# A change to a kernel

A Trainium2 kernel in raw Bass. Each change is traced through the code before it is run; then its result is given, and at the end why.

## The inputs

From the reference program:

~~~python
kernel_name = 'mk_adj_ffn_d2_adj_r2_1c24be'
~~~

The reference program's inputs, by name, type and shape:

~~~text
x: float32 [4096, 128]
adj: float32 [4096, 4096]
L0_gnn_W_in1: float32 [128, 256]
L0_gnn_b_in1: float32 [256]
L0_gnn_W_out1: float32 [256, 256]
L0_gnn_b_out1: float32 [256]
L0_gnn_W_self1: float32 [128, 256]
L0_gnn_b_self1: float32 [256]
L0_gnn_g1: float32 [256]
L0_gnn_be1: float32 [256]
L0_gnn_W_in2: float32 [256, 128]
L0_gnn_b_in2: float32 [128]
L0_gnn_W_out2: float32 [128, 128]
L0_gnn_b_out2: float32 [128]
L0_gnn_W_self2: float32 [256, 128]
L0_gnn_b_self2: float32 [128]
L0_gnn_g2: float32 [128]
L0_gnn_be2: float32 [128]
L0_ffn_gate_w: float32 [128, 8]
L0_ffn_gate_b: float32 [8]
L0_ffn_w1: float32 [8, 128, 512]
L0_ffn_b1: float32 [8, 512]
L0_ffn_w2: float32 [8, 512, 128]
L0_ffn_b2: float32 [8, 128]
L1_gnn_W: float32 [128]
L1_ffn_route_id: int32 [64]
L1_ffn_Wi: float32 [256, 128]
L1_ffn_bi: float32 [256]
L1_ffn_Wr: float32 [2, 16, 256, 256]
L1_ffn_br: float32 [2, 16, 256]
L1_ffn_Ws: float32 [2, 1, 256, 256]
L1_ffn_bs: float32 [2, 1, 256]
L1_ffn_Wo: float32 [128, 256]
L1_ffn_bo: float32 [128]
~~~

## The kernel

This version passes the check below. Parts that the changes do not touch are left out, as marked.

~~~python
from contextlib import ExitStack
import concourse.bass as bass
from concourse import mybir
F32 = mybir.dt.float32
BF16 = mybir.dt.bfloat16
I8 = mybir.dt.int8
I32 = mybir.dt.int32
U32 = mybir.dt.uint32
ALU = mybir.AluOpType
ACT = mybir.ActivationFunctionType
AX = mybir.AxisListType
ds = bass.ds
P = 128
N = 4096
D = 128
DH = 256
NT = N // P
BT = 4
BW = BT * P
NB = N // BW
HT = NT // 2
HALF = HT * BW
QT = NT // 4
QUART = QT * BW
E1 = 8
F1 = 512
FK = F1 // P
CAP = -(-5 * N // (4 * E1))
# ... lines 29 to 33 left out
XPARTS = tuple((t, t + BT) for t in range(0, NT, BT))
# ... lines 35 to 40 left out
SB = BW // SEG
KH = DH // P
L2 = 2
SH = SB // 2
# ... lines 45 to 47 left out
ROWS2 = [t for q in ORDER2 for t in range(q * QT, (q + 1) * QT)]
# ... lines 49 to 59 left out
def build(nc, A, out):
    ctx = ExitStack()
    with ctx:
# ... lines 63 to 66 left out
        def sem(name):
            return ctx.enter_context(nc.semaphore(name))
        thr_d = nc.dram_tensor("thr_d", [NB, BW], F32).ap()
        disp_d = nc.dram_tensor("disp_d", [E1 * CAP, ROW], F32).ap()
# ... lines 71 to 73 left out
        S = sb("S", [P, NT * D])
        U = sb("U", [P, NT * D])
        R = sb("R", [P, NT * D])
# ... lines 77 to 87 left out
        wgate = sb("wgate", [P, E1])
        rb = sb("rb", [P, NT])
        ne = sb("ne", [P, NT])
# ... lines 91 to 99 left out
        rstd = small[:, 40:48]
# ... lines 101 to 103 left out
        WORK = 24 * 256 + 88
        work = sb("work", [P, WORK])
        def part(at, n):
            return work[:, at:at + n]
        pA, thr, aT = [part(BW * i, BW) for i in range(3)]
        hT = [part(BW * i, BW) for i in (3, 4)]
        own = part(5 * BW, BW)
        z1 = part(6 * BW, BT * DH)
        h1T = part(8 * BW, KH * BW)
        junk = part(10 * BW, CW // 4).bitcast(I8)
        turned_sums = part(11 * BW, BW)
        p2T, xb, o2, hnT, msk = [part(BW * i, BW) for i in range(5)]
        thr2 = [part(BW * (5 + i), BW) for i in range(2)]
        rows = part(7 * BW, BT * ROW)
        at = 7 * BW + BT * ROW
        g2, be2 = part(at, D), part(at + D, D)
        at += 2 * D
        lg, ex, sc, cw, w8, ends, gbc, shift = [part(at + 32 * i, 32) for i in range(8)]
        at += 256
        lmax, esum, slot_f, tok, over, limit = [part(at + 4 * i, 4) for i in range(6)]
        at += 24
        off, placed, gsum = [part(at + E1 * i, E1) for i in range(3)]
        at += 3 * E1
        idx = part(at, BT).bitcast(U32)
        at += 4
# ... lines 129 to 135 stand in the diff
        early = 7 * BW - (F1 + FK * D + D + FK)
        assert early >= at + F1 + FK * D and early >= 4 * BW
        e_w1 = [part(early, F1), part(at, F1)]
        e_w2 = [part(early + F1, FK * D), part(at + F1, FK * D)]
        at = 7 * BW
        e_b2 = [part(early + F1 + FK * D, D), part(at, D)]
        e_b1 = [part(early + F1 + FK * D + D, FK), part(at + D, FK)]
        at += D + FK
        e_idx = [part(at + 8 * i, CT).bitcast(U32) for i in range(2)]
        at += 16
        e_xT = U[:, 0:CAP]
        e_hm = U[:, CAP:(1 + FK) * CAP]
# ... lines 148 to 151 left out
        w_i = part(at, DH)
        at += DH
        w_o = part(at, KH * D)
        at += KH * D
        b_o = part(at, D)
        at += D
        b_i = part(at, KH)
        b_r = part(at + KH, L2 * KH * E2)
        at += KH + L2 * KH * E2
        b_s = part(at, L2 * KH)
        w_g = part(at + L2 * KH, 1)
        at += L2 * KH + 1
        route_sb = part(at, N // SEG)[0:1].bitcast(I32)
        assert at + N // SEG <= WORK
        F2_INPUTS = [(w_i, "WiT"), (w_o, "WoT"), (b_o, "bo_bc"), (b_i, "bi"), (b_r, "br"), (b_s, "bs"),
                     (w_g, "gnn_W"), (route_sb[:, :], "route")]
        oT, x3_even, hn3, hT3, ob = [part(BW * i, BW) for i in range(5)]
        x3_odd = part(at + N // SEG, BW)
        assert at + N // SEG + BW <= WORK
        def x3_of(k):
            return (x3_even, x3_odd)[k % 2]
        h_b = part(5 * BW, KH * BW)
        h_a = U[:, 0:KH * BW]
# ... lines 175 to 182 left out
        NQ = NT // 2
# ... lines 184 to 189 left out
        at = 4 * NQ * HC
# ... lines 191 to 193 left out
        at = KH * BW + 2 * BW
        S4 = [form_buffer(U[:, at + QP * SW * i:at + QP * SW * (i + 1)]) for i in range(2)]
# ... lines 196 to 212 left out
        def turned(k, g, pair, m):
            if k == NB:
                return (T, PA)[g % 2][m][:, pair * P:(pair + 1) * P]
            return T[g % 2][:, (pair * KH + m) * P:(pair * KH + m + 1) * P]
        h_last = ring[1][0][:, 0:KH * BW]
        b_last = small[:, 48:48 + L2 * KH * SB].rearrange("p (lm s) -> p lm s", lm=L2 * KH, s=SB)
        raw = [U[:, KH * BW + BW * i:KH * BW + BW * (i + 1)] for i in range(2)]
        mv3 = e_rows[0][:, 0:2 * NT]
        rstd3, nm3, ve3 = [e_rows[0][:, NT * i:NT * (i + 1)] for i in range(2, 5)]
        def tiles(ap, n=BT, w=D):
            return ap.rearrange("p (t d) -> p t d", t=n, d=w)
# ... lines 224 to 226 left out
        fill = U[:, 0:10 * ROW]
# ... lines 228 to 242 left out
        zeros = U[:, 10 * ROW:10 * ROW + BW]
# ... lines 244 to 246 left out
        mv0, rstd0, ve0, st0 = z1[:, 0:2 * NT], z1[:, 2 * NT:3 * NT], z1[:, 3 * NT:4 * NT], z1[:, 4 * NT:10 * NT]
# ... lines 248 to 250 left out
        SR = pb("SR", [P, BW])
        SM = pb("SM", [P, BW])
        T = [pb(f"T{i}", [P, BW]) for i in range(2)]
        O = [pb(f"O{i}", [P, BW]) for i in range(2)]
        HB = [PA[0], PA[1], SR, SM]
        LB = [SR, SM, O[0], O[1]]
        YB = [O[0], O[1], T[0]]
        def parts_of(e):
            return EPARTS if e < E1 - 1 else LPARTS
# ... lines 260 to 296 left out
        s_thr2 = [sem(f"s_thr2{i}") for i in range(2)]
        s_clean2 = sem("s_clean2")
        s_quart2 = sem("s_quart2")
        s_agg2 = sem("s_agg2")
        s_p2 = sem("s_p2")
        s_t2 = sem("s_t2")
        s_t2u = sem("s_t2u")
        s_mv2 = sem("s_mv2")
        s_shift = sem("s_shift")
        s_rows = sem("s_rows")
        s_rstd2 = sem("s_rstd2")
        s_xb = sem("s_xb")
        s_x1 = sem("s_x1")
# ... lines 310 to 315 stand in the diff
        s_oh = sem("s_oh")
        s_cum = sem("s_cum")
        s_idx = sem("s_idx")
        s_sc = sem("s_sc")
        s_rin = [sem(f"s_rin{i}") for i in range(2)]
        s_tags = sem("s_tags")
        s_ein = [sem(f"s_ein{i}") for i in range(2)]
        s_xTp = sem("s_xTp")
        s_xT = sem("s_xT")
        s_h1 = sem("s_h1")
        s_hm = sem("s_hm")
# ... lines 327 to 376 left out
        def peeled(eng, step, drain):
            for k in range(NB):
                step(k, k % 2, k // 2, k > 0, k < NB - 1)
# ... lines 380 to 387 left out
        def alone(eng):
            eng.sem_inc(ticks[eng], 1)
        adjc, adjT = A["adj_cols"], A["adjT_cols"]
        x_t = A["x"].rearrange("(t p) d -> p t d", p=P)
# ... lines 392 to 394 left out
        def store_half(eng, h):
            n = BT // 2
            at = (NB - 1) * BT + h * n
            eng.dma_start(out_t[:, at:at + n, :], tiles(ob[:, h * n * D:(h + 1) * n * D], n)).then_inc(s_last[h], 16)
        block = ctx.enter_context(nc.Block())
        @block.sync
        def _(sp):
            def load_x(c):
                lo, hi = XPARTS[c]
                sp.dma_start(S[:, lo * D:hi * D], A["x_cols"][:, lo * D:hi * D]).then_inc(s_xin[c], 16)
# ... lines 405 to 415 left out
            for dst, name in WEIGHTS:
                sp.dma_start(dst, A[name]).then_inc(s_wts, 16)
# ... lines 418 to 424 left out
            def empty_buffers(k, q):
# ... lines 426 to 428 left out
                if k == 3:
                    n = E1 * CAP // 4
# ... lines 431 to 441 left out
            def block_inputs(j, slot):
                sp.wait_ge(s_clean2, j - 1)
                alone(sp)
                sp.dma_start(thr2[slot][:, :], thr_d[ds(j, 1), :].to_broadcast([P, BW])).then_inc(s_thr2[slot], 16)
            def load_xb(j):
                sp.wait_ge(s_x1, j + 1)
                alone(sp)
                sp.dma_start(tiles(xb), x_t[:, ds(j * BT, BT), :]).then_inc(s_xb, 16)
            def tail_inputs():
                sp.wait_ge(s_u2u, 2 * NB)
                sp.wait_ge(s_own, NB)
# ... lines 453 to 458 stand in the diff
                    if n < 3:
                        sp.wait_ge(s_quart2, (j - 2) * 3 + n + 1)
                    else:
                        sp.wait_ge(s_agg2, j - 1)
                    alone(sp)
                    load_quarter(sp, adjc, j, slot, q)
                    if n == 1:
                        if j == 2:
                            tail_inputs()
                        load_xb(j - 2)
# ... lines 469 to 472 left out
            for n, q in enumerate(ORDER2):
                if n < 3:
                    sp.wait_ge(s_quart2, (NB - 2) * 3 + n + 1)
                else:
                    sp.wait_ge(s_agg2, NB - 1)
                load_quarter(sp, adjT, 0, 1, q)
            load_xb(NB - 1)
            def load_weights(e, par):
                sp.dma_start(e_w1[par], A["w1"][ds(e, 1)].rearrange("o p f -> (o p) f")).then_inc(s_ein[par], 16)
                sp.dma_start(e_w2[par], A["w2"][ds(e, 1)].rearrange("o p f -> (o p) f")).then_inc(s_ein[par], 16)
                sp.dma_start(e_b1[par], A["b1"][ds(e, 1)].rearrange("o p f -> (o p) f")).then_inc(s_ein[par], 16)
# ... lines 484 to 491 stand in the diff
                    sp.wait_ge(s_agg2, NB)
                at = q % 2 * QUART
                sp.dma_start(ring[0][q // 2][:, at:at + QUART], A["Wr"][q // 2, :, at:at + QUART]).then_inc(s_ring[0][q], 16)
            sp.wait_ge(s_sc, 16 * NT)
            def load_rows(e, par):
                sp.dma_start(tiles(e_rows[par], CT, ROW), disp_t[:, ds(e * CT, CT), :]).then_inc(s_rin[par], 16)
            load_rows(0, 0)
            load_rows(1, 1)
            load_weights(1, 1)
            for dst, name in F2_INPUTS:
                sp.dma_start(dst, A[name]).then_inc(s_wts3, 16)
            for e in range(2, E1):
# ... lines 504 to 509 left out
                load_weights(e, e % 2)
# ... lines 511 to 514 left out
            for par in range(2):
                sp.wait_ge(s_sc2[par], 16 * CT * E1 // 2)
            for c, (lo, hi) in enumerate(CHUNKS):
                sp.dma_start(tiles(R[:, lo * D:hi * D], hi - lo), y_t[:, lo:hi, :]).then_inc(s_yin[c], 16)
# ... lines 519 to 563 left out
        def _(act):
            def check(k, q):
# ... lines 566 to 573 left out
                for col in range(q * NC // 2, (q + 1) * NC // 2):
                    src = ring[slot][col // NC][:, col % NC * CW:(col % NC + 1) * CW]
                    act.drain()
                    last = nc.scalar.activation(junk, src, ACT.Gelu, scale=GELU_SCALE, accum_out=csum[slot][:, col:col + 1])
                if q == 3:
                    last.then_inc(s_cnt, 1)
            def evac_hT(k):
                act.wait_ge(s_hTp, k + 1)
                nc.scalar.copy(hT[k % 2], T[0][:, :]).then_inc(s_hT, 1)
            def normalise(k):
                act.wait_ge(s_rstd, k + 1)
                alone(act)
                for t in range(BT):
                    zt = z1[:, t * DH:(t + 1) * DH]
                    last = nc.scalar.activation(zt, zt, ACT.Identity, bias=nm[:, t:t + 1], scale=rstd[:, t:t + 1])
                last.then_inc(s_z, 1)
            def relu_h1(k):
# ... lines 591 to 593 left out
                for f in range(KH):
                    last = nc.scalar.activation(h1T[:, f * BW:(f + 1) * BW], T[f][:, :], ACT.Relu,
# ... lines 596 to 603 left out
                check(k, 0)
                check(k, 1)
                normalise(k - 1)
                relu_h1(k - 1)
                check(k, 2)
                check(k, 3)
            normalise(NB - 1)
            relu_h1(NB - 1)
            def step2(k, slot, rnd, prev, nxt):
                if not prev:
                    return
# ... lines 615 to 622 stand in the diff
                        at = (NB - 1) * BW + t * D
                        last = nc.scalar.activation(rows[:, t * ROW:t * ROW + D], S[:, at:at + D], ACT.Identity,
                                                    bias=placed[:, BT + t:BT + t + 1], scale=rstd[:, t:t + 1])
                    last.then_inc(s_rows, 1)
                act.wait_ge(s_l2, k)
                nc.scalar.activation(ex, lg, ACT.Exp).then_inc(s_ex, 1)
            peeled(act, step2, lambda k: step2(k, 0, 0, True, False))
            def expert(e, par):
                act.wait_ge(s_xTp, e + 1)
                nc.scalar.copy(e_xT[:, 0:BW], T[0][:, :])
                nc.scalar.copy(e_xT[:, BW:CAP], T[1][:, 0:CAP - BW]).then_inc(s_xT, 1)
                act.wait_ge(s_ein[par], (e // 2 + 1) * 64)
                if e == E1 - 1:
# ... lines 636 to 647 left out
            for e in range(E1):
# ... lines 649 to 659 left out
            def last_inputs():
                for h in range(2):
                    act.wait_ge(s_hn3p, NB + h)
                    nc.scalar.copy(hT3[:, h * HW:(h + 1) * HW], T[h][:, h * HW:(h + 1) * HW]).then_inc(s_hT3, 1)
# ... lines 664 to 674 left out
            def scaled_sum(k):
                act.wait_ge(s_agg3, k)
                act.wait_ge(s_oTt, k)
                nc.scalar.activation(oT, PA[1][:, :], ACT.Copy, scale=w_g[:, 0:1]).then_inc(s_oT, 1)
            def step3(k, slot, rnd, prev, nxt):
                if not prev:
                    for s in range(SB):
                        e = act.value_load(route_sb[0:1, ds((NB - 1) * SB + s, 1)], min_val=0, max_val=E2 - 1)
                        last = nc.scalar.copy(b_last[:, :, s:s + 1], b_r.rearrange("p (lm e) -> p lm e", lm=L2 * KH, e=E2)[:, :, ds(e, 1)])
# ... lines 684 to 691 left out
                nc.scalar.copy(hT3, T[1][:, :]).then_inc(s_hT3, 1)
# ... lines 693 to 696 left out
                for n in range(L2 * SB):
                    l, s = n // SB, n % SB
                    dst = (h_b, h_a)[l]
                    if n == SB and k in SPLIT:
                        act.wait_ge(s_cross, k)
                        nc.scalar.copy(Eh, PA[0][:, 0:SW])
                        nc.scalar.copy(Ex[HC:P, :], PA[0][0:HC, 0:SW]).then_inc(s_e, 1)
                        act.wait_ge(s_f, k)
                        alone(act)
                        nc.scalar.copy(Fx[0:HC, :], Fh[HC:P, :])
                        nc.scalar.copy(Fx[HC:P, :], Fh[0:HC, :])
                        nc.scalar.activation(Eh, Eh, ACT.Copy, scale=w_g[:, 0:1]).then_inc(s_fx, 1)
# ... lines 709 to 723 left out
        def _(pool):
# ... lines 725 to 734 left out
            def inv_sqrt(n, var, s_in, at_in, s_out, nth, ve=ve, rstd=rstd):
# ... lines 736 to 740 left out
                nc.gpsimd.tensor_tensor(rstd[:, 0:n], ve[:, 0:n], neg_half[:, 0:1].to_broadcast([P, n]), ALU.pow).then_inc(s_out, 1)
            mv8 = tiles(mv[:, :], 8, 2)
            nc.gpsimd.memset(at_last, 0.0)
            for c, (lo, hi) in enumerate(XPARTS):
                inv_sqrt(hi - lo, tiles(mv0, NT, 2)[:, lo:hi, 1], s_mv0, c + 1, s_rstd0, c + 1, ve0[:, lo:hi], rstd0[:, lo:hi])
# ... lines 746 to 757 left out
            nc.gpsimd.memset(tiles(fill, 10, ROW)[:, :, D + 1], NOWHERE).then_inc(s_zero, 1)
            def moments(k):
# ... lines 760 to 764 left out
                nc.gpsimd.tensor_tensor(rstd[:, 0:BT], ve[:, 0:BT], neg_half[:, 0:1].to_broadcast([P, BT]), ALU.pow)
                pool.drain()
                nc.gpsimd.tensor_tensor(nm, nm, rstd[:, 0:BT], ALU.mult).then_inc(s_rstd, 1)
            def own_T2(k):
# ... lines 769 to 771 left out
                nc.gpsimd.tensor_tensor(tiles(own), tiles(U[:, at]), ne[:, blk(k) * BT:(blk(k) + 1) * BT].unsqueeze(2).to_broadcast([P, BT, D]), ALU.mult)
# ... lines 773 to 779 left out
            nc.gpsimd.iota(w8, pattern=[[0, BT], [-1, E1]], base=E1, channel_multiplier=0, allow_small_or_imprecise_dtypes=True)
            nc.gpsimd.iota(ends, pattern=[[0, BT], [CAP, E1]], base=CAP - 1, channel_multiplier=0, allow_small_or_imprecise_dtypes=True)
            nc.gpsimd.iota(off, pattern=[[CAP, E1]], base=-1, channel_multiplier=0, allow_small_or_imprecise_dtypes=True)
            nc.gpsimd.iota(tok, pattern=[[P, BT]], base=0, channel_multiplier=1, allow_small_or_imprecise_dtypes=True).then_inc(s_const, 1)
            pool.wait_ge(s_fill, FILLED)
            def step2(k, slot, rnd, prev, nxt):
                if not prev:
                    return
                for nth in (2 * k - 1, 2 * k):
                    pool.wait_ge(s_mv2, nth)
                    alone(pool)
                    nc.gpsimd.tensor_tensor(rstd[:, 0:BT], ve[:, 0:BT], neg_half[:, 0:1].to_broadcast([P, BT]), ALU.pow).then_inc(s_rstd2, 1)
# ... lines 792 to 795 left out
                for t in range(BT):
                    nc.gpsimd.indirect_dma_start(disp_d, bass.IndirectOffsetOnAxis(ap=idx[:, t:t + 1], axis=0),
                                                 rows[:, t * ROW:(t + 1) * ROW], None,
                                                 bounds_check=E1 * CAP - 1, oob_is_err=False).then_inc(s_sc, 16)
            peeled(pool, step2, lambda k: step2(k, 0, 0, True, False))
            for i in range(E1 // 2):
# ... lines 802 to 809 left out
            for c, (lo, hi) in enumerate(CHUNKS):
                pool.wait_ge(s_mv3, c + 1)
                alone(pool)
                power = nc.gpsimd.tensor_tensor(rstd3[:, lo:hi], ve3[:, lo:hi], neg_half[:, 0:1].to_broadcast([P, hi - lo]), ALU.pow)
# ... lines 814 to 820 left out
            def store_rows(k):
                pool.wait_ge(s_out, k + 1)
                alone(pool)
                nc.gpsimd.dma_start(out_t[:, ds((k - 1) * BT, BT), :], tiles(ob)).then_inc(s_stored, 16)
            def add_bias(k, normed):
                pool.wait_ge(s_hn3, normed)
                alone(pool)
                nc.gpsimd.tensor_tensor(tiles(x3_of(k)), tiles(x3_of(k)), b_o.unsqueeze(1).to_broadcast([P, BT, D]), ALU.add).then_inc(s_x3b, 1)
# ... lines 829 to 834 left out
            for h in range(2):
                some = slice(h * H2, (h + 1) * H2)
                inv_sqrt(H2, mv8[:, some, 1], s_mv4, NB + h, s_rstd4, first_power + NB + h, ve[:, some], rstd[:, some])
# ... lines 838 to 840 left out
        def _(dve):
            mv8 = tiles(mv[:, :], 8, 2)
# ... lines 843 to 862 left out
            def moments_x(c):
# ... lines 864 to 872 left out
                nc.vector.memset(tiles(S[:, lo * D:hi * D], hi - lo)[:, :, LAST:D], 1.0)
# ... lines 874 to 886 left out
            def verdict(k):
# ... lines 888 to 897 left out
                nc.vector.tensor_tensor(tiles(empties), identb.unsqueeze(1).to_broadcast([P, BT, P]), nn.unsqueeze(2).to_broadcast([P, BT, P]),
                                        ALU.mult).then_inc(s_diag, 1)
            def row_of_sums(src):
# ... lines 901 to 909 left out
                nc.vector.tensor_copy(fix_turn[0:32, :].rearrange("p (b j) -> p b j", b=16, j=32), tot.unsqueeze(2).to_broadcast([32, 16, 32]))
# ... lines 911 to 916 left out
            def masked_products(k):
# ... lines 918 to 935 left out
                nc.vector.tensor_scalar(SR[:, :], fix_acc, 0.0, None, ALU.is_le)
# ... lines 937 to 969 left out
            def self_rows(k):
                for u in range(2):
                    dve.wait_ge(s_self, k * 2 + u + 1)
                    alone(dve)
                    some = slice(u * 2 * DH, (u + 1) * 2 * DH)
                    nc.vector.tensor_copy(z1[:, some], O[u][:, :]).then_inc(s_zpre, 1)
# ... lines 976 to 989 left out
            def layer2_inputs(k):
                dve.drain()
                for u in range(2):
# ... lines 993 to 999 left out
                    nc.vector.tensor_tensor(tiles(U[:, cols], 2), src[:, :, 0:D], b_us[:, 0:D].unsqueeze(1).to_broadcast([P, 2, D]), ALU.add)
                    nc.vector.tensor_tensor(tiles(R[:, cols], 2), src[:, :, D:2 * D], b_us[:, D:2 * D].unsqueeze(1).to_broadcast([P, 2, D]),
# ... lines 1002 to 1015 left out
            def empty_rows(k):
                dve.wait_ge(s_hT, k + 1)
                alone(dve)
                nc.vector.tensor_tensor(pA, SR[:, :], hT[k % 2], ALU.mult)
                dve.drain()
                nc.vector.tensor_tensor(aT, aT, pA, ALU.add).then_inc(s_aT, 1)
            def fold_weights():
# ... lines 1023 to 1028 left out
                nc.vector.tensor_copy(tiles(t_in1d, KH, P)[:, :, LAST], t_bin1).then_inc(s_wprep, 1)
                nc.vector.tensor_tensor(b_us[:, D:2 * D], b_us[:, D:2 * D], t_bs2, ALU.add)
                dve.wait_ge(s_wprod, 1)
                nc.vector.tensor_copy(W_s1, SR[:, 0:DH])
                nc.vector.tensor_copy(W_io, O[0][:, 0:DH])
                nc.vector.tensor_copy(W_us[:, :, 0:D], tiles(O[1][:, 0:2 * D], KH))
# ... lines 1035 to 1056 left out
            def mask2(j, slot, landed):
                for q in range(4):
                    dve.wait_ge(s_ring[slot][q], landed)
                    alone(dve)
                flag = dve.value_load(flags[0:1, ds(j, 1)], min_val=0, max_val=2 * P)
                with dve.If(flag > 0):
                    mask_block(slot, thr2[slot], msk)
                dve.drain().then_inc(s_clean2, 1)
# ... lines 1065 to 1071 left out
            def e3(ap):
                return tiles(ap, BT, E1)
            def bce(ap):
                return ap.unsqueeze(2).to_broadcast([P, BT, E1])
            def bct(ap):
                return ap.unsqueeze(1).to_broadcast([P, BT, E1])
            rows3 = tiles(rows, BT, ROW)
            def normed_rows(x1, tiles_of):
                for t in tiles_of:
                    nc.vector.tensor_scalar(rows[:, t * ROW:t * ROW + D], x1[t], mv8[:, t, 0:1], rstd[:, t:t + 1], ALU.subtract, ALU.mult)
            def add_branch(k):
# ... lines 1083 to 1087 left out
                for t in range(BT):
                    c = slice(t * D, (t + 1) * D)
                    last = nc.vector.scalar_tensor_tensor(o2[:, c], T[0][:, c], rb4[:, t:t + 1], R[:, ds(j * BW + t * D, D)], ALU.mult, ALU.add)
                last.then_inc(s_t2u, 1)
                dve.drain()
                ot = [o2[:, t * D:(t + 1) * D] for t in range(BT)]
                lnorm_stats(lambda t: ot[t])
                for t in range(BT):
                    nc.vector.scalar_tensor_tensor(ot[t], ot[t], mv8[:, t, 0:1], g2, ALU.subtract, ALU.mult)
                dve.drain()
                lnorm_scale(k, 0)
                for t in range(BT):
                    nc.vector.scalar_tensor_tensor(ot[t], ot[t], rstd[:, t:t + 1], be2, ALU.mult, ALU.add)
                dve.drain()
                dve.wait_ge(s_xb, k * 16)
                alone(dve)
# ... lines 1104 to 1116 stand in the diff
                    nc.vector.tensor_scalar(placed[:, 0:BT], mv8[:, 0:BT, 0], -1.0, None, ALU.mult)
                dve.drain()
                lnorm_scale(k, 1)
                nc.vector.tensor_tensor(e3(shift), e3(shift), bce(rstd[:, 0:BT]), ALU.mult)
# ... lines 1121 to 1132 stand in the diff
                nc.vector.tensor_tensor(lg, lg, shift, ALU.add)
                dve.drain()
                nc.vector.tensor_reduce(lmax, e3(lg), AX.X, ALU.max)
                dve.drain()
                nc.vector.tensor_tensor(e3(sc), e3(lg), bce(lmax), ALU.is_equal)
                dve.drain()
                nc.vector.tensor_tensor(sc, sc, w8, ALU.mult)
                nc.vector.tensor_tensor(e3(lg), e3(lg), bce(lmax), ALU.subtract).then_inc(s_l2, 1)
                dve.drain()
                nc.vector.tensor_reduce(over, e3(sc), AX.X, ALU.max)
                dve.drain()
                nc.vector.tensor_tensor(e3(oh), e3(sc), bce(over), ALU.is_equal).then_inc(s_oh, 1)
                dve.drain()
                nc.vector.tensor_tensor(cw, ends, oh, ALU.mult)
                dve.wait_ge(s_ex, k)
                alone(dve)
                nc.vector.tensor_reduce(esum, e3(ex), AX.X, ALU.add)
                dve.drain()
# ... lines 1151 to 1156 stand in the diff
                dve.drain()
                nc.vector.tensor_tensor(cw, cw, oh, ALU.mult)
                dve.drain()
                nc.vector.tensor_reduce(slot_f, e3(cw), AX.X, ALU.add)
                dve.drain()
                nc.vector.tensor_tensor(over, slot_f, limit, ALU.is_gt)
                dve.drain()
                nc.vector.scalar_tensor_tensor(idx, over, NOWHERE, slot_f, ALU.mult, ALU.add).then_inc(s_idx, 1)
                if k < NB:
                    nc.vector.tensor_reduce(placed, SM[:, BT * E1:2 * BT * E1].rearrange("p (t e) -> p e t", t=BT, e=E1), AX.X, ALU.add)
                    dve.drain()
                    nc.vector.tensor_tensor(off, off, placed, ALU.add)
                dve.drain()
            dve.wait_ge(s_const, 3)
            dve.wait_ge(s_wts2, 48)
            dve.wait_ge(s_gsum, 1)
            alone(dve)
            nc.vector.tensor_copy(gsum, SR[:, BT * E1:(BT + 1) * E1])
# ... lines 1175 to 1183 stand in the diff
                alone(dve)
                for l in range(L2):
                    for kk in range(KH):
                        diag = w_s[:, (l * KH + kk) * DH + kk * P:(l * KH + kk) * DH + (kk + 1) * P]
                        nc.vector.tensor_tensor(diag, diag, ident[:, :], ALU.add)
            for k in range(1, NB - 1):
                step2(k, k % 2, (k + 1) // 2)
                if k == 3:
                    self_weights()
            for k in (NB - 1, NB):
                add_branch(k)
                route(k)
            dve.wait_ge(s_agg2, NB)
# ... lines 1197 to 1201 left out
            def tags(e, par):
                dve.wait_ge(s_rin[par], (e // 2 + 1) * 16)
                alone(dve)
                nc.vector.tensor_copy(e_tags[par], tiles(e_rows[par], CT, ROW)[:, :, D:D + 2]).then_inc(s_tags, 1)
                dve.drain()
            def expert(e, par, rnd):
                def read(n):
# ... lines 1209 to 1211 left out
                    return nc.vector.tensor_tensor(tiles(e_y[par][:, lo * D:hi * D], hi - lo), tiles(YB[n][:, 0:(hi - lo) * D], hi - lo),
                                                   e_b2[par].unsqueeze(1).to_broadcast([P, hi - lo, D]), ALU.add)
# ... lines 1214 to 1234 left out
                if e == E1 - 2:
# ... lines 1236 to 1243 left out
                elif e < E1 - 1:
# ... lines 1245 to 1257 left out
            def add_self(i):
# ... lines 1259 to 1262 left out
                shared = w_s[:, l * KH * DH:(l + 1) * KH * DH].unsqueeze(1).to_broadcast([P, SLICE, KH * DH])
# ... lines 1264 to 1268 left out
            for e in range(E1):
                expert(e, e % 2, e // 2 if e >= 2 else None)
                if e + 2 < E1:
# ... lines 1272 to 1284 left out
            def moments_y(c):
# ... lines 1286 to 1294 left out
                last = nc.vector.tensor_scalar(ve3[:, lo:hi], tiles(mv3, NT, 2)[:, lo:hi, 1], LN_EPS, None, ALU.add)
                if c >= FIRST:
                    last = nc.vector.tensor_scalar(nm3[:, lo:hi], tiles(mv3, NT, 2)[:, lo:hi, 0], -1.0, None, ALU.mult)
# ... lines 1298 to 1317 left out
            def relu_rows(k, g):
# ... lines 1319 to 1321 left out
                for m in range(KH):
                    src = (T, PA)[g % 2][m][:, 0:SH * SEG]
                    bias = b_last[:, l * KH + m, s:s + SH].unsqueeze(2).to_broadcast([P, SH, SEG])
                    add = nc.vector.tensor_tensor(tiles(group_rows(g, m), SH, SEG), tiles(src, SH, SEG), bias, ALU.add)
# ... lines 1326 to 1330 left out
            def last_hn3():
# ... lines 1332 to 1339 left out
                for h in range(2):
                    dve.wait_ge(s_rstd4, NB + h)
                    alone(dve)
                    for t in range(h * H2, (h + 1) * H2):
                        c = slice(t * D, (t + 1) * D)
                        last = nc.vector.tensor_scalar(hn3[:, c], x3[:, c], mv8[:, t, 0:1], rstd[:, t:t + 1], ALU.subtract, ALU.mult)
# ... lines 1346 to 1401 left out
            def add_outer(b):
# ... lines 1403 to 1411 left out
                else:
                    dve.drain()
                    for half, some in ((Eh, slice(0, SW)), (Fh, slice(SW, BW))):
                        nc.vector.scalar_tensor_tensor(oT[:, some], PA[1][:, some], w_g[:, 0:1], half, ALU.mult, ALU.add).then_inc(s_oT, 1)
            def aggregate_rows(k):
# ... lines 1417 to 1419 left out
                nc.vector.tensor_tensor(x3, T[0][:, :], R[:, ds((k - 1) * BW, BW)], ALU.add).then_inc(s_x3, 1)
                dve.drain()
                stats(lambda t: x3[:, t * D:(t + 1) * D], BT).then_inc(s_mv4, 1)
            def normed(k):
# ... lines 1424 to 1426 left out
                for t in range(BT):
                    c = slice(t * D, (t + 1) * D)
                    last = nc.vector.tensor_scalar(hn3[:, c], x3[:, c], mv8[:, t, 0:1], rstd[:, t:t + 1], ALU.subtract, ALU.mult)
                last.then_inc(s_hn3, 1)
            def out_rows3(k):
# ... lines 1432 to 1438 left out
                nc.vector.tensor_tensor(ob, (PA[0] if k == NB - 1 else SR)[:, :], x3_of(k), ALU.add).then_inc(s_out, 1)
# ... lines 1440 to 1485 left out
            for h in range(2):
# ... lines 1487 to 1489 left out
                nc.vector.tensor_tensor(ob[:, at], T[h][:, at], x3_of(NB)[:, at], ALU.add).then_inc(s_out, 1)
            dve.drain()
        @block.tensor
        def _(pe):
            def weight_products():
                pe.wait_ge(s_wprep, 1)
                pe.wait_ge(s_const, 2)
                nc.tensor.matmul(SR[:, 0:DH], minus, t_s1, start=True, stop=False)
                nc.tensor.matmul(SR[:, 0:DH], at_last, t_b1, start=False, stop=True)
# ... lines 1499 to 1506 left out
            def empty_cols(k):
                pe.wait_ge(s_diag, k + 1)
                nc.tensor.matmul(SM[:, 2 * BT:2 * BT + 1], onesb[:, :], bad, start=True, stop=True)
                nc.tensor.matmul(SR[:, :], onesb[:, :], empties, start=True, stop=True).then_inc(s_erow, 1)
            def products(X, slot, lo, hi, s_quarter, order=range(NT), bank=None):
                out_T = PA[slot if bank is None else bank]
                for n in range(lo, hi):
                    t = order[n]
                    mm = nc.tensor.matmul(out_T[:, :], X[:, t * D:(t + 1) * D], ring[slot][t // HT][:, (t % HT) * BW:(t % HT + 1) * BW],
                                          start=n == 0, stop=n == NT - 1)
                    if n % QT == QT - 1 and n < NT - 1:
                        mm.then_inc(s_quarter, 1)
                return mm
            def products1(k, lo, hi):
                slot = slot_of(k)
                for t in range(lo, hi):
# ... lines 1523 to 1532 left out
                    mm = nc.tensor.matmul(PA[k % 2][:, :], S[:, t * D:(t + 1) * D], ring[slot][t // HT][:, (t % HT) * BW:(t % HT + 1) * BW],
                                          start=t == 0, stop=t == NT - 1)
# ... lines 1535 to 1544 left out
            def out_rows(k):
# ... lines 1546 to 1550 left out
            def turn_h(k):
# ... lines 1552 to 1555 left out
                for t in range(BT):
                    at = blk(k) * BW + t * P
                    last = nc.tensor.transpose(T[0][:, t * P:(t + 1) * P], S[:, at:at + P], ident[:, :])
                last.then_inc(s_hTp, 1)
            def turn_z(k):
                pe.wait_ge(s_z, k + 1)
                pe.wait_ge(s_hT, min(k + 2, NB))
                for f in range(KH):
                    for t in range(BT):
                        last = nc.tensor.transpose(T[f][:, t * P:(t + 1) * P], z1[:, t * DH + f * P:t * DH + (f + 1) * P], ident[:, :])
                last.then_inc(s_zT, 1)
            def layer2_products(k):
                pe.wait_ge(s_h1T, k + 1)
                for t in range(BT):
                    if t % 2 == 0:
                        pe.wait_ge(s_o1u, k * BT + t + 2)
                    o = O[t // 2][:, (t % 2) * 2 * D:(t % 2 + 1) * 2 * D]
                    for f in range(KH):
# ... lines 1574 to 1580 stand in the diff
                done = 0
                for n, piece, back in pieces:
                    if n > done:
                        products1(k, done, n)
                    piece(k - back)
                    done = n
                products1(k, done, NT).then_inc(s_agg, 1)
            pe.wait_ge(s_const, 1)
            for _ in range(WARM):
# ... lines 1590 to 1596 stand in the diff
                for t in range(BT):
                    last = nc.tensor.transpose(T[0][:, t * P:(t + 1) * P], p2T[:, t * P:(t + 1) * P], ident[:, :])
                last.then_inc(s_t2, 1)
            def tail_b(k):
                pe.wait_ge(s_x1, k + 1)
                for t in range(BT):
                    at = (k - 1) * BW + t * P
# ... lines 1604 to 1610 stand in the diff
            def tail_d(k):
                pe.wait_ge(s_oh, k)
                nc.tensor.matmul(SM[:, 0:BT * E1], tri[:, :], oh, start=True, stop=False)
                for t in range(1, BT):
                    nc.tensor.matmul(SM[:, t * E1:BT * E1], onesb[:, :], oh[:, 0:(BT - t) * E1], start=False, stop=t == BT - 1)
                nc.tensor.matmul(SM[:, BT * E1:2 * BT * E1], onesb[:, :], oh, start=True, stop=True).then_inc(s_cum, 1)
            def step2(k, slot, rnd, prev, nxt):
                sl = 1 - slot
                if not prev:
                    pe.wait_ge(s_clean, NB - 1)
                    pe.wait_ge(s_u2u, 2 * (NB - 1))
                    done = 0
                    for n, piece, back in L1_PIECES:
                        if back == 0:
                            continue
                        if n > done:
                            products(U, sl, done, n, s_quart2, ROWS2, slot)
                        piece(NB - 1)
                        done = n
                    pe.wait_ge(s_aT, NB)
                    nc.tensor.matmul(SR[:, BT * E1:(BT + 1) * E1], ones[:, :], wgate[:, :], start=True, stop=True).then_inc(s_gsum, 1)
                    products(U, sl, done, NT - BT, s_quart2, ROWS2, slot)
                    pe.wait_ge(s_u2u, 2 * NB)
                    products(U, sl, NT - BT, NT, s_quart2, ROWS2, slot).then_inc(s_agg2, 1)
                    return
                if k == 1:
                    pe.wait_ge(s_clean, NB)
                pe.wait_ge(s_clean2, k + 1)
# ... lines 1639 to 1651 stand in the diff
                tail_b(k)
                tail_c(k)
                keep_warm(1, S[:, 0:BW], PA[0])
                tail_d(k)
            peeled(pe, step2, last2)
            def turn_rows(par, rnd):
                pe.wait_ge(s_rin[par], rnd * 16 + 16)
                xr = e_rows[par]
                for q in range(CT):
                    bank, c = (T[0], q) if q < BT else (T[1], 0)
                    last = nc.tensor.transpose(bank[:, c * P:(c + 1) * P], xr[:, q * ROW:q * ROW + D], ident[:, :])
                last.then_inc(s_xTp, 1)
            def expert(e, par, rnd, more):
                pe.wait_ge(s_ein[par], rnd * 64 + 64)
                pe.wait_ge(s_xT, e + 1)
                if e == E1 - 1:
# ... lines 1668 to 1714 left out
            for e in range(E1):
                expert(e, e % 2, e // 2, e < E1 - 1)
            pe.wait_ge(s_sc2[1], 16 * CT * E1 // 2)
            keep_warm(2, ring[1][0][:, 0:BW], PA[0])
            def products3(k, bank, lo, hi):
                for t in range(lo, hi):
# ... lines 1721 to 1728 left out
                    mm = nc.tensor.matmul(PA[bank][:, :], S[:, t * D:(t + 1) * D], ring[1][t // HT][:, (t % HT) * BW:(t % HT + 1) * BW],
                                          start=t == 0, stop=t == NT - 1)
                    if t % QT == QT - 1 and t < NT - 1:
# ... lines 1732 to 1773 left out
            def turn_hn3_half(h):
                pe.wait_ge(s_hn3, NB + h)
                pe.wait_ge(s_l, (NB - 1) * NG - 1 + h)
                for t in range(h * H2, (h + 1) * H2):
                    last = nc.tensor.transpose(T[h][:, t * P:(t + 1) * P], hn3[:, t * P:(t + 1) * P], ident[:, :])
# ... lines 1779 to 1784 left out
            def turn_sum(k):
# ... lines 1786 to 1788 left out
                for t in range(BT):
                    last = nc.tensor.transpose(T[0][:, t * P:(t + 1) * P], oT[:, t * P:(t + 1) * P], ident[:, :])
                last.then_inc(s_oTt, 1)
            def turn_hn3(k):
                pe.wait_ge(s_hn3, k)
                for t in range(BT):
                    last = nc.tensor.transpose(T[1][:, t * P:(t + 1) * P], hn3[:, t * P:(t + 1) * P], ident[:, :])
# ... lines 1796 to 1803 left out
            def routed(k, g):
                l, half = g * SH // SB, g % (SB // SH)
# ... lines 1806 to 1816 left out
                for pair in range(SH // 2):
                    s0 = half * SH + 2 * pair
# ... lines 1819 to 1832 left out
            def out_proj(k):
                if k < NB:
                    pe.wait_ge(s_l, k * NG)
                for t in range(BT):
# ... lines 1837 to 1839 left out
                    for kk in range(KH):
                        for h in range(2):
                            at = kk * BW + t * P + h * HC
                            mm = nc.tensor.matmul((T[t // 2] if k == NB else PA[0] if k == NB - 1 else SR)[h * HC:(h + 1) * HC, t * D:(t + 1) * D], h_a[:, at:at + HC],
# ... lines 1844 to 1902 left out
            products3(0, 1, 0, NT).then_inc(s_agg3, 1)
# ... lines 1904 to 1906 left out
def kernel(**inputs):
    import numpy as _np
# ... lines 1909 to 1911 left out
    g = {k: _np.asarray(v) for k, v in inputs.items()}
    def cols(M):
        return M.reshape(NT, P, NB, BW).transpose(2, 1, 0, 3).reshape(NB, P, NT * BW)
    def bc(v):
        return _np.broadcast_to(v.reshape(1, -1), (P, v.size))
    def by_part(W):
        return W.reshape(-1, P, W.shape[1]).transpose(1, 0, 2)
    def rep(v):
        return _np.broadcast_to(v.reshape(-1, P).T[:, :, None], (P, v.size // P, P)).reshape(P, -1)
    L = {
        "x": g["x"],
        "adj_cols": cols(g["adj"]),
        "adjT_cols": cols(g["adj"].T),
        "x_cols": g["x"].reshape(NT, P, D).transpose(1, 0, 2).reshape(P, NT * D),
        "first_weights": _np.concatenate([
            by_part(_np.ascontiguousarray(g["L0_gnn_W_in1"].T)).reshape(P, -1), by_part(g["L0_gnn_W_out1"]).reshape(P, -1),
            g["L0_gnn_W_in2"].T, g["L0_gnn_W_out2"], rep(g["L0_gnn_b_in2"]), bc(g["L0_gnn_b_self2"]), g["L0_gnn_W_self1"],
            g["L0_gnn_b_in1"].reshape(KH, P).T], axis=1),
        "first_biases": _np.stack([g["L0_gnn_b_out1"], g["L0_gnn_b_self1"]]),
        "b_out2_bc": bc(g["L0_gnn_b_out2"]),
# ... lines 1932 to 1937 stand in the diff
        "w1": g["L0_ffn_w1"],
        "w2": g["L0_ffn_w2"].reshape(E1, FK, P, D).transpose(0, 2, 1, 3).reshape(E1, P, FK * D),
        "b1": g["L0_ffn_b1"].reshape(E1, FK, P).transpose(0, 2, 1),
        "b2_bc": _np.broadcast_to(g["L0_ffn_b2"][:, None, :], (E1, P, D)),
        "gnn_W": g["L1_gnn_W"].reshape(P, 1),
        "route": g["L1_ffn_route_id"].reshape(1, -1),
        "WiT": g["L1_ffn_Wi"].T,
        "bi": g["L1_ffn_bi"].reshape(KH, P).T,
        "Wr": g["L1_ffn_Wr"].reshape(L2, E2, DH, KH, P).transpose(0, 4, 1, 3, 2).reshape(L2, P, E2 * KH * DH),
        "br": g["L1_ffn_br"].reshape(L2, E2, KH, P).transpose(3, 0, 2, 1).reshape(P, L2 * KH * E2),
        "WsT": g["L1_ffn_Ws"].reshape(L2, DH, KH, P).transpose(3, 0, 2, 1).reshape(P, L2 * KH * DH),
        "bs": g["L1_ffn_bs"].reshape(L2, KH, P).transpose(2, 0, 1).reshape(P, L2 * KH),
        "WoT": by_part(_np.ascontiguousarray(g["L1_ffn_Wo"].T)).reshape(P, -1),
        "bo_bc": bc(g["L1_ffn_bo"]),
    }
    nc = _bacc.Bacc("TRN2", target_bir_lowering=False, num_devices=1)
    arrays, A = {}, {}
    for name, a in L.items():
        a = _np.ascontiguousarray(a)
        arrays[f"in_{name}"] = a
        A[name] = nc.dram_tensor(f"in_{name}", a.shape, _mybir.dt.from_np(a.dtype), kind="ExternalInput").ap()
    out = nc.dram_tensor("out_x", (N, D), F32, kind="ExternalOutput").ap()
    build(nc, A, out)
    r = _run(nc, [arrays], core_ids=[0])
    return r.results[0]["out_x"]
~~~

## The check

Each version is built for the chip and then run in the instruction-level simulator with its race detector on. The run must end, and the outputs must be finite and agree with the reference within bounds. A version can fail by a data race, a semaphore race, a deadlock, NaN or inf, wrong values, a read of memory that it has not written, or a refusal by the build. The simulator fills memory that was never written with NaN and refuses most reads of bytes that still belong to an earlier tile.

## Change 1, to the kernel above

~~~diff
--- before.py
+++ after.py
@@ -129,7 +129,13 @@
         oh = part(at, 16).bitcast(BF16)
         at += 16
         rb4 = part(at, 4)
-        assert at + 4 <= WORK
+        at += 4
+        gate_rows = part(at, E1 * D)
+        at += E1 * D
+        gate_part = [part(at, BW), hnT, msk]
+        assert at + BW <= WORK
+        BY_ROWS = range(1, NB)
+        HALVES = 2 * BT
         at = 0
         e_rows = [part(at + CT * ROW * i, CT * ROW) for i in range(2)]
         at += 2 * CT * ROW
@@ -310,6 +316,9 @@
         s_hn2p = sem("s_hn2p")
         s_hn2T = sem("s_hn2T")
         s_lg = sem("s_lg")
+        s_gate_rows = sem("s_gate_rows")
+        s_gate_part = sem("s_gate_part")
+        s_gate_sum = sem("s_gate_sum")
         s_gsum = sem("s_gsum")
         s_l2 = sem("s_l2")
         s_ex = sem("s_ex")
@@ -453,6 +462,7 @@
                 sp.dma_start(g2, A["g2_bc"]).then_inc(s_wts2, 16)
                 sp.dma_start(be2, A["be2_bc"]).then_inc(s_wts2, 16)
                 sp.dma_start(gbc, A["gate_b_bc"]).then_inc(s_wts2, 16)
+                sp.dma_start(gate_rows, A["gate_rows"]).then_inc(s_gate_rows, 16)
                 sp.dma_start(w_s, A["WsT"]).then_inc(s_wself, 16)
             def refill2(j, slot):
                 for n, q in enumerate(ORDER2):
@@ -484,8 +494,11 @@
                 sp.dma_start(e_b2[par], A["b2_bc"][ds(e, 1)].rearrange("o p f -> (o p) f")).then_inc(s_ein[par], 16)
             sp.wait_ge(s_clean2, NB)
             alone(sp)
-            load_weights(0, 0)
             for n, q in enumerate(ORDER2):
+                if n == 2:
+                    sp.wait_ge(s_gate_sum, (NB - 1) * HALVES)
+                    alone(sp)
+                    load_weights(0, 0)
                 if n < 3:
                     sp.wait_ge(s_quart2, (NB - 1) * 3 + n + 1)
                 else:
@@ -615,8 +628,19 @@
                 act.wait_ge(s_agg2, k)
                 act.wait_ge(s_t2, k)
                 nc.scalar.copy(p2T, PA[1 - slot][:, :]).then_inc(s_p2, 1)
-                act.wait_ge(s_hn2p, k)
-                nc.scalar.copy(hnT, T[1][:, :]).then_inc(s_hn2T, 1)
+                if k in BY_ROWS:
+                    for n in range(HALVES):
+                        act.wait_ge(s_gate_part, (k - 1) * HALVES + n + 1)
+                        alone(act)
+                        part_of = gate_part[n % len(gate_part)]
+                        for i in range(E1 // 2):
+                            some = part_of[:, i * D:(i + 1) * D]
+                            at = n * (E1 // 2) + i
+                            last = nc.scalar.activation(some, some, ACT.Copy, accum_out=lg[:, at:at + 1])
+                        last.then_inc(s_gate_sum, 1)
+                else:
+                    act.wait_ge(s_hn2p, 1)
+                    nc.scalar.copy(hnT, T[1][:, :]).then_inc(s_hn2T, 1)
                 if k == NB:
                     act.wait_ge(s_shift, 1)
                     for t in range(BT):
@@ -1104,13 +1128,29 @@
                 x1 = S[:, ds(j * BW, BW)]
                 nc.vector.scalar_tensor_tensor(x1, o2, 0.0, xb, ALU.max, ALU.add).then_inc(s_x1, 1)
                 dve.drain()
+            def gate_products(k, x1, halves):
+                half = E1 // 2
+                if k == 1 and halves[0] == 0:
+                    dve.wait_ge(s_gate_rows, 16)
+                    alone(dve)
+                for n in halves:
+                    t, h = n // 2, n % 2
+                    if n >= len(gate_part):
+                        dve.wait_ge(s_gate_sum, (k - 1) * HALVES + n + 1 - len(gate_part))
+                        alone(dve)
+                    nc.vector.tensor_tensor(tiles(gate_part[n % len(gate_part)], half), x1[t].unsqueeze(1).to_broadcast([P, half, D]),
+                                            tiles(gate_rows[:, h * half * D:(h + 1) * half * D], half), ALU.mult).then_inc(s_gate_part, 1)
             def route(k):
                 j = k - 1
                 if k > 1:
                     dve.wait_ge(s_sc, (k - 1) * (16 * BT))
                     alone(dve)
                 x1 = [S[:, ds(j * BW + t * D, D)] for t in range(BT)]
+                if k in BY_ROWS:
+                    gate_products(k, x1, range(0, 3))
                 lnorm_stats(lambda t: x1[t])
+                if k in BY_ROWS:
+                    gate_products(k, x1, range(3, 4))
                 nc.vector.tensor_tensor(e3(shift), bct(gsum), bce(mv8[:, 0:BT, 0]), ALU.mult)
                 nc.vector.tensor_copy(rows3[:, :, D + 1], tok)
                 if k == NB:
@@ -1121,12 +1161,19 @@
                 if k == NB:
                     nc.vector.tensor_tensor(placed[:, BT:2 * BT], placed[:, 0:BT], rstd[:, 0:BT], ALU.mult).then_inc(s_shift, 1)
                 else:
+                    gate_products(k, x1, range(4, 5))
                     normed_rows(x1, range(BT))
+                    gate_products(k, x1, range(5, HALVES))
                 dve.drain()
                 nc.vector.tensor_tensor(shift, gbc, shift, ALU.subtract)
-                dve.wait_ge(s_lg, k)
-                alone(dve)
-                nc.vector.tensor_tensor(e3(lg), e3(SR[:, 0:BT * E1]), bce(rstd[:, 0:BT]), ALU.mult)
+                if k in BY_ROWS:
+                    dve.wait_ge(s_gate_sum, k * HALVES)
+                    alone(dve)
+                    nc.vector.tensor_tensor(e3(lg), e3(lg), bce(rstd[:, 0:BT]), ALU.mult)
+                else:
+                    dve.wait_ge(s_lg, 1)
+                    alone(dve)
+                    nc.vector.tensor_tensor(e3(lg), e3(SR[:, 0:BT * E1]), bce(rstd[:, 0:BT]), ALU.mult)
                 if k < NB:
                     nc.vector.tensor_scalar(tok, tok, float(BW), None, ALU.add)
                 dve.drain()
@@ -1151,6 +1198,10 @@
                 nc.vector.tensor_reduce(limit, e3(cw), AX.X, ALU.add)
                 nc.vector.reciprocal(rows3[:, :, D], esum)
                 dve.drain()
+                if k < NB - 1:
+                    dve.wait_ge(s_thr2[k % 2], (k + 1) // 2 * 16)
+                    alone(dve)
+                    mask2(k + 1, k % 2, (k + 1) // 2 * 16 + 64)
                 dve.wait_ge(s_cum, k)
                 alone(dve)
                 nc.vector.tensor_tensor(e3(cw), e3(SM[:, 0:BT * E1]), bct(off), ALU.add)
@@ -1175,9 +1226,6 @@
             dve.drain()
             def step2(k, slot, n_rnd):
                 add_branch(k)
-                dve.wait_ge(s_thr2[slot], n_rnd * 16)
-                alone(dve)
-                mask2(k + 1, slot, n_rnd * 16 + 64)
                 route(k)
             def self_weights():
                 dve.wait_ge(s_wself, 16)
@@ -1574,7 +1622,7 @@
                         mm = nc.tensor.matmul(o, h1T[:, f * BW + t * P:f * BW + (t + 1) * P], W_us[:, f, :], start=f == 0, stop=f == KH - 1)
                     if t % 2 == 1:
                         mm.then_inc(s_u2, 1)
-            L1_PIECES = ((2, turn_h, 0), (4, empty_cols, 1), (8, out_rows, 1), (18, turn_z, 1),
+            L1_PIECES = ((2, turn_h, 0), (5, empty_cols, 1), (9, out_rows, 1), (19, turn_z, 1),
                          (22, layer2_products, 1), (28, self_rows, 0))
             FIRST_PIECES = ((29, turn_h, 0), (30, lambda k: weight_products(), 0))
             def step(k, pieces):
@@ -1590,7 +1638,7 @@
                 nc.tensor.matmul(PA[1][:, 0:P], ident[:, :], ident[:, :], start=True, stop=True)
             step(0, FIRST_PIECES)
             for k in range(1, NB):
-                step(k, L1_PIECES if k > 1 else L1_PIECES[:2] + ((5, self_rows, 1),) + L1_PIECES[2:])
+                step(k, L1_PIECES if k > 1 else L1_PIECES[:2] + ((6, self_rows, 1),) + L1_PIECES[2:])
             def tail_a(k):
                 pe.wait_ge(s_p2, k + 2)
                 pe.wait_ge(s_t2u, k)
@@ -1604,7 +1652,7 @@
                     last = nc.tensor.transpose(T[1][:, t * P:(t + 1) * P], S[:, at:at + P], ident[:, :])
                 last.then_inc(s_hn2p, 1)
             def tail_c(k):
-                pe.wait_ge(s_hn2T, k)
+                pe.wait_ge(s_hn2T, 1)
                 for t in range(BT):
                     last = nc.tensor.matmul(SR[:, t * E1:(t + 1) * E1], hnT[:, t * P:(t + 1) * P], wgate[:, :], start=True, stop=True)
                 last.then_inc(s_lg, 1)
@@ -1639,13 +1687,9 @@
                 pe.wait_ge(s_p2, k + 1)
                 products(U, sl, 0, 2, s_quart2, ROWS2, slot)
                 tail_a(k)
-                products(U, sl, 2, 16, s_quart2, ROWS2, slot)
-                tail_b(k)
-                products(U, sl, 16, 19, s_quart2, ROWS2, slot)
-                tail_c(k)
-                products(U, sl, 19, 25, s_quart2, ROWS2, slot)
+                products(U, sl, 2, 28, s_quart2, ROWS2, slot)
                 tail_d(k)
-                products(U, sl, 25, NT, s_quart2, ROWS2, slot).then_inc(s_agg2, 1)
+                products(U, sl, 28, NT, s_quart2, ROWS2, slot).then_inc(s_agg2, 1)
             def last2(k):
                 tail_a(k)
                 keep_warm(6, S[:, 0:BW], PA[0])
@@ -1932,6 +1976,7 @@
         "W_self2": by_part(g["L0_gnn_W_self2"]),
         "gb1": _np.concatenate([g["L0_gnn_g1"].reshape(KH, P).T, g["L0_gnn_be1"].reshape(KH, P).T], axis=1),
         "gate_w": g["L0_ffn_gate_w"],
+        "gate_rows": bc(_np.ascontiguousarray(g["L0_ffn_gate_w"].T)),
         "g2_bc": bc(g["L0_gnn_g2"]),
         "be2_bc": bc(g["L0_gnn_be2"]),
         "gate_b_bc": _np.tile(bc(g["L0_ffn_gate_b"]), (1, BT)),
~~~

### Trace

1. Hunks in order.
 - Layout: `gate_rows` (1024 words) and `gate_part` = a new 512-word buffer, `hnT`, `msk`.
 - Three semaphores are added.
 - `tail_inputs` gets a DMA of `gate_rows`.
 - `load_weights(0, 0)` moves behind `s_gate_sum` 56.
 - ACT sums eight halves into `lg` for k=1..7, and keeps the `hnT` copy for k=8.
 - DVE gets `gate_products`, a new source for `lg`, and `mask2` moved into `route`.
 - PE piece positions shift, and `tail_b`/`tail_c` stay only in `last2`.
 - Host: `gate_rows` array.

2. Space. `rows` starts at 3584. With ROW = D+2 = 130 (its line is left out, but `e_tags` takes `D:D + 2`), `at` is 4104. It then goes +256 = 4360, +256 = 4616, +24 = 4640, +24 = 4664, +4 = 4668, `oh` 4684, `rb4` 4688, `gate_rows` 5712, buffer 6224. WORK is 24*256+88 = 6232, so the assert holds with 8 words (32 bytes) left.

3. Does the `gate_rows` DMA land on live phase 1 data? Words 4688..5712 overlap `h1T` (4096..5120), `junk` (from 5120) and `turned_sums` (5632..6144). `tail_inputs` waits `s_u2u` 2*NB = 16, which DVE raises after `layer2_products(7)`. That needed `s_h1T` 8 from `relu_h1(7)`, issued on ACT after `check(7, 3)`; ACT is strict FIFO. So `h1T` and `junk` are finished. The uses of `turned_sums` are left out. Its place with the phase 1 sums puts them ahead of the last DVE `s_u2u`, and no printed line uses it later.

4. Who writes `gate_rows` before the first read? The DMA adds 16 to `s_gate_rows`, and DVE waits 16 at k=1, n=0. The SP queue issues it at `j == 2`, before `load_xb(0)`, which `add_branch(1)` needs anyway. No cycle appears.

5. Handshake for k=1. Products n=0,1,2 go to buffers 0,1,2 and raise `s_gate_part` to 3. n=3 waits `s_gate_sum` >= 1 and reuses buffer 0. n=4 waits 2, n=7 waits 5. ACT waits n+1 each time. The ranges 0-3, 3-4, 4-5, 5-8 give eight. For k=4 the base is 24, so n=3 waits 25 and ACT waits 25..32. For k=7 the base is 48 and the end is 56. At k+1, n=0..2 have no wait, but `route(k)` waited `k * HALVES`, so all three buffers are free.

6. Indices. ACT writes column n*4+i = t*8 + h*4 + i, tile t and expert h*4+i. DVE takes `gate_rows` from h*4*128, and the host array is `gate_w.T` flattened, so row e is expert e. This is the same product as `tail_c`. The mean and rstd corrections still follow.

7. Is `lg` overwritten early? ACT at k+1, n=0 waits a product that DVE issues after all its drained `lg` work of k, and after its wait for `s_ex` k, so ACT's own Exp of k is covered too. DVE reads `lg` only after `s_gate_sum` k*8, and the increment sits on the fourth activation of a FIFO engine. Each activation has its own accumulator column and its own 128 words, in place with identical input and output patterns. The Trainium skill gives ACTIVATE an accumulator output along the free dimension; `check` already uses it without clearing.

8. Does `msk` clash between mask and gate? `mask2(k+1)` now runs after the `s_gate_sum` k*8 wait, so ACT has left `msk`. The next product into `msk` is on DVE after `mask2`'s drain. In time for `hnT` at k=8, the ACT copy follows `s_hn2p` 1, which follows `s_x1` 9, which follows DVE's wait for 56.

9. Could the moved `mask2` deadlock? PE `step2(k)` waits `s_clean2` k+1, that is `mask2(k)`, now inside `route(k-1)`. Before it, `route(k-1)` needs ACT's sums and Exp of k-1. ACT needs `s_agg2` k-1 and `s_t2` k-1, both raised by PE work of earlier steps, and `add_branch(k-1)` needs `tail_a(k-1)` in PE `step2(k-1)`. `mask2` stands ahead of `s_cum`, and `s_oh` is raised before it, so `tail_d(k-1)` can pass. The ring quarters for block k need `s_quart2` of step k-2 and `s_agg2` k-1; `load_xb(k-2)` on SP needs `add_branch(k-2)`. All are earlier than the wait.

10. Counts of the moved mask: k=1..6 call `mask2(k + 1, k % 2, ...)` with round (k+1)//2, exactly the old arguments, and `thr2` waits (k+1)//2*16. The guard `k < NB - 1` keeps 7 and 8 out. `s_clean2` still ends at 8.

11. Does `load_weights(0, 0)` overwrite live words? `early` = 3584-1156 = 2428, so it meets `msk` (2048..2560) and `thr2`. `s_clean2` 8 covers the masks, and `s_gate_sum` 56 covers ACT and DVE use of `msk`. SP holds at n=2 with two quarters already loaded; the 56 needs only `route(7)` products and ACT, neither of which needs those SP loads. `F2_INPUTS` and expert 1 loads follow `s_sc` 16*NT, which follows `route(8)`.

12. PE without `tail_b`/`tail_c`: `tail_d(k)` waits `s_oh` k, later than the lost `s_x1` and `s_hn2T`. The SM bank's earlier readers are on DVE before `s_oh` k. Products 0-2, 2-28, 28-32 cover all rows and raise quarters at 7, 15, 23. `s_hn2p`, `s_hn2T`, `s_lg` all reach 1 once, and all waits ask 1. SR's `gsum` column was read long before `tail_c(8)`.

13. Piece positions 2, 5, 6, 9, 19, 22, 28 stay ascending, so `products1` covers every row in order; the first `step2` takes 5, 9, 19, 22 below NT-BT = 28. The pieces' own semaphore waits keep their order.

14. New DVE operands are fp32 SBUF pairs from partition 0 with a broadcast; legal. Extra DVE work between `lnorm_scale` and `normed_rows` writes only gate buffers, and the drain before `shift` stays. fp32 sums differ from PE's only in rounding.

15. Forecast: no fault follows from the printed lines. The riskiest access is ACT's in-place sum in `msk` beside the mask and the early expert weights, closed by `dve.wait_ge(s_gate_sum, k * HALVES)` and `sp.wait_ge(s_gate_sum, (NB - 1) * HALVES)`. What remains open is the unseen use of `turned_sums`.

Verdict before the run: it passes the check (chance of passing: 82 in 100).

### Result

The version passed the check.

## Why change 1 passed

A near version failed with a data race:

~~~text
RaceCondition: Single-core race (core 0)
WRITE(work) without proper synchronization with prior op WRITE(work) which is DVE instruction #909, but this WRITE is only synchronized with DVE instructions through #906. The current op is SDMA packets on HWDGE queue of SP (qSPDynamicHW) engines 0,1,2,3,4,5,6,7,8,9,10,11,12,13,14,15 (#117 on engine 0).
Prior Instruction I-10112 : DVE TensorTensor out=[dt.float32@work_set+2048:[[6232, 128], [1, 512]]] in=[dt.float32@S_set+3200:[[4096, 128], [0, 4], [1, 128]], dt.float32@work_set+4688:[[6232, 128], [1, 512]]] op=AluOpType.mult  update:S[s_gate_part]++1
[cut]
~~~

From that version to this one:

~~~diff
--- before.py
+++ after.py
@@ -495,6 +495,9 @@
             sp.wait_ge(s_clean2, NB)
             alone(sp)
-            load_weights(0, 0)
             for n, q in enumerate(ORDER2):
+                if n == 2:
+                    sp.wait_ge(s_gate_sum, (NB - 1) * HALVES)
+                    alone(sp)
+                    load_weights(0, 0)
                 if n < 3:
                     sp.wait_ge(s_quart2, (NB - 1) * 3 + n + 1)
~~~

The weakest place is `load_weights(0, 0)`. Its buffers start at `early` = 2428, inside `msk` (words 2048..2560), and `msk` is now also `gate_part[2]`. `s_clean2` reaches NB = 8 with `mask2(7)`, which runs inside `route(6)`, so it says nothing about the products of `route(7)`.

The near version issued the load after that wait and, earlier on SP, `load_xb(NB - 1)`'s wait for `s_x1` 8, which reaches only to the end of `add_branch(7)`, before these products. Its message names DVE #909, a write of 512 words at 2048 reading `S` at 3200. As 3200 = 6*512 + 1*128, this is k = 7, t = 1, and `gate_rows` offset 4688 gives h = 0, so n = 2: the product into `msk`. The DMA was synchronized only through DVE #906. Words 2428..2560 are shared, so the DMA is the load into `e_w1[0]`.

The passing version adds `sp.wait_ge(s_gate_sum, (NB - 1) * HALVES)`, that is 56. ACT raises the 56th count only after waiting for `s_gate_part` 56 and finishing its in-place sums, so both engines are done with `msk`. SP waits there without a cycle: route(7)'s sums need neither these weights nor the `Wr` quarters.

The deciding rule, from the message and the code: a DMA that SP issues over a buffer needs a wait that covers the last access to it by every engine.

The trace in hindsight. The forecast was right. Step 11 decided it: it places `early` at 2428 over `msk`, separates the masks (`s_clean2` 8) from the gate use (`s_gate_sum` 56), and checks that SP cannot block route(7). Step 15 names the same buffer and the early expert weights as the riskiest place, and the near version's message confirms that choice, though the access it names is DVE's product, not ACT's sum.

Step 2 inferred ROW = 130, whose line is left out, from `D:D + 2`; the message's offset 4688 agrees with it. Step 3 left the use of `turned_sums` open; the pass settles this for the simulator's race check, while a run on a chip is not run.

To carry over. When a scratch buffer gains a new user, take each later DMA that overwrites any of its words and check that its wait covers the new user's last write and read, not only the old user's.
